# A change to a kernel

A Trainium2 kernel in raw Bass. Each change is traced through the code before it is run; then its result is given, and at the end why.

## The inputs

From the reference program:

~~~python
kernel_name = 'mk_lm_tower_d1_tok_ids1024_r4_27d7bc'
~~~

The reference program's inputs, by name, type and shape:

~~~text
x: int32 [16, 512]
L0_tok_emb_0: float32 [5000, 256]
L0_tok_proj_0: float32 [256, 256]
L0_tok_emb_1: float32 [5000, 64]
L0_tok_proj_1: float32 [256, 64]
L0_tok_emb_2: float32 [15000, 16]
L0_tok_proj_2: float32 [256, 16]
L0_tok_emb_3: float32 [7000, 4]
L0_tok_proj_3: float32 [256, 4]
L0_attn_ln1_w: float32 [256]
L0_attn_ln1_b: float32 [256]
L0_attn_Wqk: float32 [64, 256]
L0_attn_bqk: float32 [64]
L0_attn_Wv: float32 [512, 256]
L0_attn_bv: float32 [512]
L0_attn_Wg: float32 [512, 256]
L0_attn_bg: float32 [512]
L0_attn_Wo: float32 [256, 512]
L0_attn_bo: float32 [256]
L0_attn_ln2_w: float32 [256]
L0_attn_ln2_b: float32 [256]
L0_attn_gamma: float32 [4, 64]
L0_attn_beta: float32 [4, 64]
L0_attn_pos_emb: float32 [65]
L0_ffn_w_router: float32 [256]
L0_ffn_W1: float32 [256, 1024]
L0_ffn_b1: float32 [1024]
L0_ffn_W2: float32 [1024, 256]
L0_ffn_b2: float32 [256]
~~~

## The kernel

This version passes the check below. Parts that the changes do not touch are left out, as marked.

~~~python
from contextlib import ExitStack
import numpy as np
import concourse.bass as bass
from concourse import mybir
ALU = mybir.AluOpType
ACT = mybir.ActivationFunctionType
AX = mybir.AxisListType
F32 = mybir.dt.float32
F32R = mybir.dt.float32r
I32 = mybir.dt.int32
P = 128
BATCHES, SEQ = 16, 512
TILES = SEQ // P
# ... lines 14 to 17 left out
D, DC = 256, 2
QK, GROUP, MAX_REL = 64, 64, 32
H, HC = 512, 4
F, FC = 1024, 8
TOP = 256
EPS = 1e-5
# ... lines 24 to 31 left out
def build(nc, a, out):
    ctx = ExitStack()
    with ctx:
# ... lines 35 to 67 left out
        ln2w_all, ln2b_all, router_all = (all_rows[:, i, :] for i in range(3))
# ... lines 69 to 77 left out
        zT = pair("zT", [P, DC, SEQ])
        stats = [sb(f"stats{i}", [P, TILES, 6]) for i in range(3)]
        mv = [sb(f"mv{i}", [P, TILES, 2]) for i in range(3)]
# ... lines 81 to 84 left out
        gate = sb("gate", [P, HC, SEQ])
        qk_act = gate[:, 0:2, :]
        x2 = gate[:, 2:4, :].rearrange("p a (b d) -> p (a b) d", d=D)
        scaled = sb("scaled", [P, 2, SEQ])
        heads = sb("heads", [P, 2, SEQ])
        lk = sb("lk", [P, TILES, 2, QK], F32R)
        v = sb("v", [P, TILES, H])
        attnT = sb("attnT", [P, TILES, P])
        kv = [sb(name, [P, H], F32R) for name in ("kv_hi_hi", "kv_lo_hi")]
# ... lines 94 to 104 left out
        y_split = [x[:, :, :].rearrange("p c n -> p (c n)").rearrange("p (t d) -> p t d", d=D) for x in zT]
# ... lines 106 to 117 left out
        ps = ctx.enter_context(nc.psum_tensor("ps", [P, 8, 512], F32))
# ... lines 119 to 125 left out
        for name, per in dict(
            rowsT_ps=4, rows_hi=4, rows_lo=4, h_ps=2, h=2, h_plus=1,
            stat0=4, mv0=4, arg0=1, rstd0=1, shift0=1, stat1=4, mv1=4, arg1=1, rstd1=1,
            stat2=4, mv2=4, arg2=1, rstd2=1, shift2=1,
            z=4, zT_ps=4, zT_hi=2, zT_lo=2,
            qk_ps=1, qk=3, scaled=4, rope=6, lq_hi=3, lq_lo=1,
            v_ps=4, v=4, v_hi=4, v_lo=4, gate_ps=4, gate=4,
            lkT_ps=1, lk_hi=1, lk_lo=1, quad_ps=1, pre=2, attn=2,
            kv_ps=4, kv_hi=2, kv_lo=1, out_ps=4, prod=4, gated_hi=4, gated_lo=4,
            wo_ps=2, t2=4, h2=4, y=4, score=4, one_plus=1, base=4,
# ... lines 136 to 171 left out
        def after(eng, name, b, k=None):
            per = PER[name]
            k = per - 1 if k is None else k
            if isinstance(b, int) and b < 0:
                return
            eng.wait_ge(sems[name], b * per + (k + 1))
# ... lines 178 to 197 left out
        def done(ins, name):
            ins.then_inc(sems[name], 1)
# ... lines 200 to 211 left out
        def f32(ap):
            return ap.bitcast(F32)
        def mm3(eng, o, lhs, rhs, start, stop, shared=False):
            eng.matmul(o, lhs[0], rhs[0], start=start, stop=False, skip_group_check=shared)
            eng.matmul(o, lhs[1], rhs[0], start=False, stop=False, skip_group_check=shared)
            return eng.matmul(o, lhs[0], rhs[1], start=False, stop=stop, skip_group_check=shared)
        def both(p, f):
            return f(p[0]), f(p[1])
        def tok(t):
            return slice(P * t, P * t + P)
        def half(t):
            return slice(D * (t % 2), D * (t % 2) + D)
        raw_proj = gate[:, 0:2, :].rearrange("p a n -> p (a n)")[:, 0:EC * D].rearrange("p (c n) -> p c n", c=EC)
# ... lines 225 to 230 left out
        raw_1 = [x.rearrange("p (c n) -> p c n", c=1) for x in rec_half]
        raw_2 = [x.rearrange("p (c n) -> p c n", c=FC // 2) for x in rec_half]
        before = scaled[:, 0, 0:P]
        bv_raw = junk[0:1, :]
        first_row = {"v": heads[:, 0, :], "g": heads[:, 1, :], "qk": scaled[:, 1, 0:P]}
        bo_raw, b2_raw = (h_plus[0:1, i:i + 2, :].rearrange("p a n -> p (a n)") for i in (0, 2))
        SPLIT = dict(proj=1, qk=2, v=3, g=4, o=5, w1=7, w2=9)
# ... lines 238 to 243 stand in the diff
        def _(sp):
            sp.dma_start(ids[:, 0:BATCHES * TILES], a["ids"]).then_inc(s_ids, 16)
            sp.dma_start(raw_proj, a["w_proj"]).then_inc(s_stage["proj"], 16)
            sp.dma_start(early[:, :], a["early"]).then_inc(s_early, 16)
            sp.dma_start(before, a["before"]).then_inc(s_before, 16)
            sp.dma_start(pos_row[:, :], a["pos"]).then_inc(s_pos, 16)
            sp.dma_start(raw_qk, a["w_qk"]).then_inc(s_stage["qk"], 16)
# ... lines 251 to 290 left out
        def _(pool):
# ... lines 292 to 298 left out
            def gather(b, between=None):
# ... lines 300 to 305 left out
                if between:
                    between()
# ... lines 308 to 312 left out
            def root(i, b):
                after(pool, f"arg{i}", b)
                after(pool, ("z", "h2", "base")[i], b - 1)
                done(pool.tensor_tensor(rstd[i][:, :], arg[i][:, :], neg_half[:, :], ALU.pow), f"rstd{i}")
                if i != 1:
                    after(pool, f"rstd{i}", b)
                    done(pool.tensor_tensor(shift[i][:, :], neg_mean[i][:, :], rstd[i][:, :], ALU.mult), f"shift{i}")
                if i == 2:
                    after(pool, "base", b - 1)
# ... lines 322 to 327 stand in the diff
                                        ln2b_all.unsqueeze(1).to_broadcast([P, TILES, D]), ALU.add), "h_plus")
            def scatter(b):
                after(pool, "base", b)
                after(pool, "slot", b)
                after(pool, "weight", b)
                done(pool.tensor_copy(rec[:, :, TOKEN].bitcast(I32), token_rows[:, bass.ds(b * TILES, TILES)]), "token")
                after_apart(pool, ("token", b, 0))
# ... lines 335 to 356 left out
            def step(b, first=False, second=False, last=False):
                if not first:
                    root(2, b - 1)
                if not first and not second:
# ... lines 361 to 369 left out
                if last:
# ... lines 371 to 374 left out
            step(1, second=True)
            with pool.Fori(2, BATCHES - 1) as b:
                step(b)
            step(BATCHES - 1, last=True)
            root(2, BATCHES - 1)
            scatter(BATCHES - 1)
            put_final(BATCHES - 2)
            put_final(BATCHES - 1)
        @block.scalar
        def _(sc):
            def split_hi(k, w, raw):
                if k in ("qk", "v", "g"):
# ... lines 387 to 393 stand in the diff
                else:
                    after(sc, "h_ps", b, 0)
                done(sc.activation(rowsT[0][:, t % 2, :], ps[:, bank, 0:EC * P], ACT.Copy), "rows_hi")
            def switch_table(function):
                sc.activation(table_probe[:, 1:2], table_probe[:, 0:1], function)
            def take_h(b, p, bank=1):
                after(sc, "h_ps", b, p)
                after(sc, "z", b - 1)
                after(sc, "h_plus", b - 1)
                done(sc.activation(h[:, 2 * p:2 * p + 2, :], ps[:, bank, :].rearrange("p (t n) -> p t n", t=2),
                                   ACT.Copy, scale=float(D ** 0.5)), "h")
            def make_z(b, p):
                after(sc, "shift0", b)
                for t in (2 * p, 2 * p + 1):
                    item(sc, "zT_ps", b, t - 2)
                    done(sc.activation(z[:, t % 2, 1:D], h[:, t, 1:D], ACT.Identity, bias=shift[0][:, t:t + 1],
                                       scale=rstd[0][:, t:t + 1]), "z")
            def make_y(b, p):
                after(sc, "shift2", b)
                scattered(sc, b - 1)
                for t in (2 * p, 2 * p + 1):
                    done(sc.activation(y[:, t, :], x2[:, t, :], ACT.Identity, bias=shift[2][:, t:t + 1],
                                       scale=rstd[2][:, t:t + 1]), "y")
            def make_base(b):
# ... lines 418 to 420 left out
                for t in range(TILES):
                    done(sc.activation(base[:, t, :], x2[:, t, :], ACT.Identity, bias=shift[2][:, t:t + 1],
                                       scale=one_plus[:, t:t + 1]), "base")
            def zT_hi(b, p):
                after(sc, "zT_ps", b, 2 * p + 1)
                after(sc, "gate_ps", b - 1)
                done(sc.activation(
                    zT[0][:, :, D * p:D * p + D].rearrange("p c (t x) -> p t c x", x=P),
                    ps[:, p, :].rearrange("p (t c x) -> p t c x", t=2, c=DC), ACT.Copy), "zT_hi")
            def take_qk(b):
                after(sc, "qk_ps", b)
                after(sc, "gated_lo", b - 1)
                done(sc.activation(qk_act[:, 0, :], ps[:, 0, :], ACT.Silu, bias=b_qk), "qk")
                for here, there in ((slice(0, QK), slice(QK, P)), (slice(QK, P), slice(0, QK))):
                    done(sc.activation(qk_act[here, 1, :], ps[there, 0, :], ACT.Silu, bias=b_qk[there, :]), "qk")
# ... lines 436 to 440 left out
                    else:
                        after(sc, "rope", b, 2 if j else 0)
                    done(sc.activation(scaled[:, j, :], qk_act[:, j, :], ACT.Identity,
                                       bias=head_bias[:, 2 * p + j:2 * p + j + 1],
                                       scale=head_gain[:, 2 * p + j:2 * p + j + 1]), "scaled")
            def take_v(b, ts):
# ... lines 447 to 453 stand in the diff
                    after(sc, "scaled", b)
                else:
                    after(sc, "base", b - 1)
                done(sc.activation(gate[:, e, :], ps[:, e % 2, :], ACT.Silu, bias=b_g[:, e:e + 1]), "gate")
            def take_ys(b):
                after(sc, "ys_ps", b)
                done(sc.activation(ys[0][:, :, :], ps[:, 7, :].rearrange("p (c n) -> p c n", c=DC), ACT.Copy), "ys_hi")
            def gelu(b, g):
                after(sc, "ff1_ps", b, g)
                item(sc, "hid_lo", b, g - 2)
                for f in (2 * g, 2 * g + 1):
                    done(sc.activation(act[:, g % 2, TOP * (f % 2):TOP * (f % 2) + TOP], ps[:, 5 + 2 * (g % 2), half(f)],
                                       ACT.Gelu_apprx_tanh, bias=b_1[:, f:f + 1]), "act")
            def hid_hi(b, g):
                after(sc, "act", b, 2 * g + 1)
                after(sc, "ff2_ps", b - 1, g)
                done(sc.activation(hid[0][:, g, :], act[:, g % 2, :], ACT.Copy), "hid_hi")
            def take_lk(b):
                after(sc, "lkT_ps", b)
                after(sc, "kv_ps", b - 1)
                done(sc.activation(lk[:, :, 0, :], ps[:, 3, 0:TILES * QK].rearrange("p (t c) -> p t c", c=QK),
                                   ACT.Copy), "lk_hi")
            def v_hi(b, ts):
                for t in ts:
                    after(sc, "v", b, t)
                    after(sc, "wo_ps", b - 1)
                    done(sc.activation(v_split[0][:, t, :], v[:, t, :], ACT.Copy), "v_hi")
            def gated_hi(b, e):
                after(sc, "prod", b, e)
                after(sc, "kv_ps", b)
                done(sc.activation(gated[0][:, e, :], gate[:, e, :], ACT.Copy), "gated_hi")
            def lq_hi(b):
                after(sc, "rope", b, 2)
                after(sc, "out_ps", b - 1)
                for o in (lq[0][0:QK, :], lq[0][QK:P, :], lq[1][0:QK, :]):
                    done(sc.activation(o, heads[0:QK, 0, :], ACT.Copy), "lq_hi")
            def take_kv(b):
# ... lines 491 to 497 stand in the diff
                done(sc.activation(half_tanh[:, :], score[:, :], ACT.Tanh, scale=0.5 / SCORE_SCALE), "tanh")
            sc.wait_ge(s_pool_set, 5)
            split_hi("proj", w_proj, raw_proj)
            for t in range(TILES):
                rows_hi(0, t, FIRST_ROWS[t])
            for p in range(2):
                take_h(0, p, FIRST_H[p])
            switch_table(ACT.Silu)
            split_hi("qk", w_qk, raw_qk)
            make_z(0, 0)
            make_z(0, 1)
            zT_hi(0, 0)
            zT_hi(0, 1)
# ... lines 511 to 514 left out
            def step(b, first=False, second=False, last=False):
                more = not last
# ... lines 517 to 522 left out
                    make_y(b - 1, 1)
                scale_heads(b, 1)
                if first:
                    split_hi("o", w_o, raw_o)
                    sc.wait_ge(s_stage["w1"], 16 * DC)
                    for c in range(DC):
# ... lines 529 to 555 stand in the diff
                if more:
# ... lines 557 to 566 stand in the diff
                    return
                if first:
                    sc.wait_ge(s_stage["w2"], 16 * 2)
                    for i in range(2):
                        sc.activation(w_2[0][:, bass.ts(i, FC // 2), :], raw_2[i], ACT.Copy).then_inc(s_whi, 1)
# ... lines 572 to 588 stand in the diff
            step(0, first=True)
            step(1, second=True)
            with sc.Fori(2, BATCHES - 1) as b:
                step(b)
            step(BATCHES - 1, last=True)
            make_y(BATCHES - 1, 0)
# ... lines 595 to 597 left out
            sc.activation(y_split[0], y, ACT.Copy).then_inc(s_y_hi, 1)
            router_tanh(BATCHES - 1)
            make_base(BATCHES - 1)
            take_ys(BATCHES - 1)
            for g in range(FC // 2):
                gelu(BATCHES - 1, g)
                hid_hi(BATCHES - 1, g)
        @block.vector
        def _(ve):
# ... lines 607 to 639 left out
            def normal_stats(i, b, p, x):
                for t in (2 * p, 2 * p + 1):
                    done(ve.bn_stats(stats[i][:, t, :], x(t)), f"stat{i}")
                after_apart(ve, (f"stat{i}", b, 2 * p + 1))
                for t in (2 * p, 2 * p + 1):
                    done(ve.bn_aggr(mv[i][:, t, :], stats[i][:, t, :]), f"mv{i}")
            def root_arg(i, b, scale, add):
                after(ve, f"mv{i}", b)
                after(ve, f"rstd{i}", b - 1)
                if i != 1:
# ... lines 650 to 656 stand in the diff
            def h_stats(b, p):
                after(ve, "h", b, p)
                normal_stats(0, b, p, lambda t: h[:, t, :])
                if p == 1:
                    root_arg(0, b, 1.0 + EPS, EPS * EPS)
            def zT_lo(b, p):
                after(ve, "zT_hi", b, p)
                o = zT[1][:, :, D * p:D * p + D].rearrange("p c (t x) -> p t c x", x=P)
                hi = f32(zT[0][:, :, D * p:D * p + D]).rearrange("p c (t x) -> p t c x", x=P)
                done(ve.tensor_tensor(o, ps[:, p, :].rearrange("p (t c x) -> p t c x", t=2, c=DC), hi,
                                      ALU.subtract), "zT_lo")
# ... lines 668 to 676 left out
            def split_lq(b):
                after(ve, "lq_hi", b)
                done(ve.tensor_tensor(lq[1][QK:P, :], heads[0:QK, 0, :], f32(lq[0][0:QK, :]), ALU.subtract), "lq_lo")
            def take_ys(b):
                after(ve, "ys_hi", b)
                done(ve.tensor_tensor(ys[1][:, :, :], ps[:, 7, :].rearrange("p (c n) -> p c n", c=DC), f32(ys[0][:, :, :]),
                                      ALU.subtract), "ys_lo")
# ... lines 684 to 686 left out
            def split_v(b, ts):
                after(ve, "wo_ps", b - 1)
                for t in ts:
                    after(ve, "v_hi", b, t)
                    done(ve.tensor_tensor(v_split[1][:, t, :], v[:, t, :], f32(v_split[0][:, t, :]),
                                          ALU.subtract), "v_lo")
            def result(b):
                after(ve, "ff2_ps", b)
                sel_loaded(ve, b)
                final_put(ve, b - 1)
                for k in range(SLOT_TILES):
                    done(ve.scalar_tensor_tensor(final[:, k, :], ps[:, 6, half(k)], sel[:, k, WEIGHT:WEIGHT + 1],
                                                 sel[:, k, D:2 * D], ALU.mult, ALU.add), "final")
            def take_lk(b):
                after(ve, "lk_hi", b)
                done(ve.tensor_tensor(lk[:, :, 1, :], ps[:, 3, 0:TILES * QK].rearrange("p (t c) -> p t c", c=QK),
                                      f32(lk[:, :, 0, :]), ALU.subtract), "lk_lo")
            def take_quad(b):
                after(ve, "quad_ps", b)
                blocks = [slice(GROUP * g, GROUP * g + GROUP) for g in range(2)]
                for g, r in enumerate(blocks):
                    done(ve.scalar_tensor_tensor(
                        pre[r, :, :], ps[r, 2, :].rearrange("p (t x) -> p t x", x=P)[:, :, r], 1.0 / GROUP,
                        rel_bias[r, :].unsqueeze(1).to_broadcast([GROUP, TILES, GROUP]), ALU.mult, ALU.add), "pre")
            def mask_quad(b):
                after(ve, "out_ps", b - 1)
                blocks = [slice(GROUP * g, GROUP * g + GROUP) for g in range(2)]
                for g, r in enumerate(blocks):
                    after(ve, "pre", b, g)
# ... lines 716 to 727 stand in the diff
                after(ve, "wo_ps", b, p)
# ... lines 729 to 750 stand in the diff
                    after(ve, "y", b, t)
                    item(ve, "score", b, t - 2)
                    done(ve.scalar_tensor_tensor(junk[:, half(t)], y[:, t, :], SCORE_SCALE, router_all, ALU.mult, ALU.mult,
                                                 accum_out=score[:, t:t + 1]), "score")
            def count_higher(b, ts):
                after(ve, "srow_ps", b)
                after(ve, "slot", b - 1)
                for t in ts:
                    room = junk8[:, SEQ * t:SEQ * t + SEQ]
                    earlier = ties[:, SEQ - P - P * t:2 * SEQ - P - P * t]
                    done(ve.scalar_tensor_tensor(room, ps[:, 4, :], score[:, t:t + 1], earlier, ALU.subtract, ALU.is_gt,
                                                 accum_out=rank[:, t:t + 1]), "rank")
            def make_slot(b):
                after(ve, "rank", b)
                scattered(ve, b - 1)
                done(ve.tensor_copy(slot[:, :], rank[:, :]), "slot")
            def make_weight(b):
                after(ve, "tanh", b)
                scattered(ve, b - 1)
                done(ve.tensor_scalar(rec[:, :, WEIGHT], half_tanh[:, :], 0.5, 0.5, ALU.mult, ALU.add), "weight")
            ve.wait_ge(s_early, 16)
            ve.wait_ge(s_before, 16)
            ve.tensor_scalar(head_gain[0:QK, 2:4], head_gain[0:QK, 2:4], 1.0 / SEQ, None, ALU.mult).then_inc(s_set, 1)
            ve.tensor_scalar(head_bias[0:QK, 2:4], head_bias[0:QK, 2:4], 1.0 / SEQ, None, ALU.mult).then_inc(s_set, 1)
# ... lines 775 to 785 left out
            for t in range(TILES):
                rows_lo(0, t, FIRST_ROWS[t])
            h_stats(0, 0)
            h_stats(0, 1)
# ... lines 790 to 794 left out
            zT_lo(0, 0)
            zT_lo(0, 1)
# ... lines 797 to 801 left out
            ve.wait_ge(s_attn_set, 1)
            ve.wait_ge(s_rel, 16 * 2)
            def step(b, first=False, second=False, last=False):
                more = not last
                rope(b, 0)
                if first:
# ... lines 808 to 852 stand in the diff
                if last:
                    take_ys(b - 1)
                    wo_stats(b, 0)
                    wo_stats(b, 1)
                    split_hidden(b - 1, 0)
                    tail2(b, 0)
                    tail2(b, 1)
                    split_hidden(b - 1, 1)
                    split_hidden(b - 1, 2)
                    return
# ... lines 863 to 879 stand in the diff
                step(b)
            step(BATCHES - 1, last=True)
            scores(BATCHES - 1, 0)
            scores(BATCHES - 1, 1)
            split_hidden(BATCHES - 2, 3)
            ve.wait_ge(s_y_hi, 1)
            ve.tensor_tensor(y_split[1], y, f32(y_split[0]), ALU.subtract).then_inc(s_y_lo, 1)
            after(ve, "h_ps", BATCHES - 1)
            for t in range(TILES):
                count_higher(BATCHES - 1, (t,))
                after(ve, "rank", BATCHES - 1, t)
                ve.tensor_scalar(picks[t], slots, rank[:, t:t + 1], None, ALU.is_equal).then_inc(s_pick, 1)
            make_slot(BATCHES - 1)
            make_weight(BATCHES - 1)
            result(BATCHES - 2)
            take_ys(BATCHES - 1)
            for g in range(FC // 2):
                split_hidden(BATCHES - 1, g)
            result(BATCHES - 1)
        @block.tensor
        def _(pe):
            def bias_products(k):
# ... lines 902 to 905 left out
                if k == "g":
                    for e in range(HC):
                        for c in range(DC):
                            m = pe.matmul(ps[:, 4, e:e + 1], raw_g[:, c, tok(e)], ln1_b[:, c:c + 1],
                                          start=(c == 0), stop=(c == 1))
                if k == "v":
# ... lines 912 to 923 stand in the diff
            def embed_mm(b, t, bank=1):
                after(pe, "rows_lo", b, t)
                if t == 0:
                    after(pe, "gate", b - 1)
                if t == 2 and bank == 1:
                    after(pe, "h", b, 0)
                for c in range(EC):
                    m = mm3(pe, ps[:, bank, half(t)], both(rowsT, lambda x: x[:, t % 2, tok(c)]),
                            both(w_proj, lambda x: x[:, c, :]), c == 0, c == EC - 1)
                if t % 2:
                    done(m, "h_ps")
            def z_T(b, p):
                after(pe, "rows_lo", b)
                after(pe, "h", b)
                for t in (2 * p, 2 * p + 1):
                    after(pe, "z", b, t)
                    for c in range(DC):
                        m = pe.transpose(ps[:, t // 2, D * (t % 2) + P * c:D * (t % 2) + P * c + P],
                                         z[:, t % 2, tok(c)], ident)
                    done(m, "zT_ps")
            def qk(b):
                after(pe, "zT_lo", b)
                for c in range(DC):
                    m = mm3(pe, ps[:, 0, :], both(w_qk, lambda x: x[:, c, :]),
                            both(zT, lambda x: x[:, c, :]), c == 0, c == 1)
                done(m, "qk_ps")
            def vs(b, ts):
                after(pe, "prod", b - 1)
# ... lines 952 to 960 stand in the diff
                if e < 2:
                    after(pe, "qk", b)
                else:
                    after(pe, "gate", b, e - 2)
                for c in range(DC):
# ... lines 966 to 973 stand in the diff
                        m = pe.transpose(ps[:, 7, TOP * c + P * k:TOP * c + P * k + P], sel[:, k, tok(c)], ident)
                done(m, "ys_ps")
            def picked(b):
                pe.wait_ge(s_y_hi, 1)
                pe.wait_ge(s_y_lo, 1)
                after(pe, "act", b - 1)
                for c in range(DC):
                    for t in range(TILES):
                        pe.wait_ge(s_pick, t + 1)
                        for i in range(2):
                            m = pe.matmul(ps[:, 7, TOP * c:TOP * c + TOP], y_split[i][:, t, tok(c)], picks[t],
                                          start=(t == 0 and i == 0), stop=(t == TILES - 1 and i == 1))
                done(m, "ys_ps")
            def ff1(b, g):
# ... lines 988 to 992 left out
                for f in (2 * g, 2 * g + 1):
                    for c in range(DC):
                        m = mm3(pe, ps[:, 5 + 2 * (g % 2), half(f)], both(w_1, lambda x: x[:, c, tok(f)]),
                                both(ys, lambda x: x[:, c, :]), c == 0, c == 1)
                done(m, "ff1_ps")
            def ff2(b, gs):
                for g in gs:
                    after(pe, "hid_lo", b, g)
                    if g == 0:
                        after(pe, "final", b - 1)
                        pe.matmul(ps[:, 6, :], ones[:, :], b2_rows[:, :], start=True, stop=False, skip_group_check=True)
                    for f in (2 * g, 2 * g + 1):
                        for k in range(SLOT_TILES):
                            slots = slice(TOP * (f % 2) + P * k, TOP * (f % 2) + P * k + P)
                            for i, j in ((0, 0), (1, 0), (0, 1)):
                                m = pe.matmul(ps[:, 6, half(k)], hid[i][:, g, slots], w_2[j][:, f, :],
                                              start=False, stop=(f == FC - 1 and j == 1),
                                              skip_group_check=True)
                    done(m, "ff2_ps")
            def quad(b):
                after(pe, "rope", b)
                after(pe, "v", b)
                for t in range(TILES):
                    m = pe.matmul(ps[:, 2, tok(t)], heads[QK:P, 1, tok(t)], heads[QK:P, 0, tok(t)],
                                  start=True, stop=True)
                done(m, "quad_ps")
                for t in range(TILES):
                    m = pe.transpose(ps[:, 3, QK * t:QK * t + QK], heads[0:QK, 1, tok(t)], ident[0:QK, 0:QK])
                done(m, "lkT_ps")
            def kvs(b):
                after(pe, "lk_lo", b)
                for t in range(TILES):
                    after(pe, "v_lo", b, t)
                    pe.matmul(ps[:, 3, :], lk[:, t, :, :], v_split[0][:, t, :], start=(t == 0), stop=(t == TILES - 1),
                              skip_group_check=True)
                    m = pe.matmul(ps[0:QK, 3, :], lk[:, t, 0, :], v_split[1][:, t, :], start=False,
                                  stop=(t == TILES - 1), skip_group_check=True)
                    done(m, "kv_ps")
            def outs(b, e):
                bank = 2 if e % 2 == 0 else 4
# ... lines 1033 to 1038 stand in the diff
                if e >= 2:
                    after(pe, "prod", b, e - 2)
                for i in range(2):
                    pe.matmul(ps[:, bank, :], kv[i][:, tok(e)], lq[i][:, :], start=(i == 0), stop=False,
                              skip_group_check=True)
                for t in range(TILES):
                    m = pe.matmul(ps[:, bank, tok(t)], v[:, t, tok(e)], attnT[:, t, :],
                                  start=False, stop=True, skip_group_check=True)
                done(m, "out_ps")
            def project(b, p):
                after(pe, "gated_lo", b)
                pe.matmul(ps[:, 3 + p, :], ones[:, :], bo_rows[:, :], start=True, stop=False, skip_group_check=True)
                for t in (2 * p, 2 * p + 1):
                    for e in range(HC):
                        m = mm3(pe, ps[:, 3 + t // 2, half(t)], both(gated, lambda x: x[:, e, tok(t)]),
                                both(w_o, lambda x: x[:, e, :]), False, e == HC - 1, shared=True)
                    if t % 2:
                        done(m, "wo_ps")
            def score_row(b):
                after(pe, "score", b)
                after(pe, "t2", b)
                for t in range(TILES):
                    m = pe.transpose(ps[:, 4, tok(t)], score[:, t:t + 1].to_broadcast([P, P]), ident)
                done(m, "srow_ps")
# ... lines 1063 to 1067 left out
            for t in range(TILES):
                rows_T(0, t, FIRST_ROWS[t])
# ... lines 1070 to 1074 left out
            embed_mm(0, 0, FIRST_H[0])
            embed_mm(0, 1, FIRST_H[0])
            bias_products("qk")
            embed_mm(0, 2, FIRST_H[1])
            embed_mm(0, 3, FIRST_H[1])
            bias_products("g")
            bias_products("v")
            z_T(0, 0)
            z_T(0, 1)
            pe.wait_ge(s_wlo, SPLIT["qk"])
            def step(b, first=False, second=False, last=False):
                more = not last
                qk(b)
                if first:
                    pe.wait_ge(s_set, 9)
# ... lines 1090 to 1126 stand in the diff
                    for g in (1, 2, 3):
# ... lines 1128 to 1137 stand in the diff
                if first:
# ... lines 1139 to 1151 stand in the diff
                    ff2(b - 1, (0,))
            step(0, first=True)
            step(1, second=True)
            with pe.Fori(2, BATCHES - 1) as b:
                step(b)
            step(BATCHES - 1, last=True)
            score_row(BATCHES - 1)
            ff2(BATCHES - 2, (2, 3))
# ... lines 1160 to 1162 left out
            ff2(BATCHES - 1, range(FC // 2))
def constants():
    half = QK // 2
    inv = (np.float32(10000.0) ** (-np.arange(half, dtype=np.float32) / np.float32(half))).astype(np.float32)
# ... lines 1167 to 1175 left out
def kernel(**inputs):
# ... lines 1177 to 1191 left out
    def swap(x):
        return np.concatenate([x[QK // 2:], x[:QK // 2]])
# ... lines 1194 to 1241 left out
~~~

## The check

Each version is built for the chip and then run in the instruction-level simulator with its race detector on. The run must end, and the outputs must be finite and agree with the reference within bounds. A version can fail by a data race, a semaphore race, a deadlock, NaN or inf, wrong values, a read of memory that it has not written, or a refusal by the build. The simulator fills memory that was never written with NaN and refuses most reads of bytes that still belong to an earlier tile.

## Change 1, to the kernel above

~~~diff
--- before.py
+++ after.py
@@ -238,6 +238,7 @@
         SCALED = dict(qk=DC, v=2 * DC + 1, g=3 * DC + 1)
         N_CONST = 16 * 5
         FIRST_ROWS, FIRST_H = (0, 5, 6, 7), (1, 2)
+        ROWS_BANK, V_BANK = (7, 0, 7, 0), (2, 3, 5, 7)
         WARMING = 16
         block = ctx.enter_context(nc.Block())
         @block.sync
@@ -322,6 +323,7 @@
                     done(pool.tensor_tensor(one_plus[:, :], rstd[2][:, :], one[:, :], ALU.add), "one_plus")
             def add_ln2b(b):
                 after(pool, "rope", b)
+                after(pool, "v_lo", b)
                 after(pool, "h", b)
                 after(pool, "h2", b - 1)
                 done(pool.tensor_tensor(h_plus[:, :, :], h[:, :, :],
@@ -387,7 +389,8 @@
                     sc.wait_ge(s_scaled, SCALED[k])
                 sc.wait_ge(s_stage[k], 16)
                 sc.activation(w[0][:, :, :], raw, ACT.Copy).then_inc(s_whi, 1)
-            def rows_hi(b, t, bank=0):
+            def rows_hi(b, t, bank=None):
+                bank = ROWS_BANK[t] if bank is None else bank
                 after(sc, "rowsT_ps", b, t)
                 if t < 2:
                     after(sc, "h_ps", b - 1)
@@ -447,7 +450,7 @@
                 for t in ts:
                     after(sc, "v_ps", b, t)
                     after(sc, "out_ps", b - 1)
-                    done(sc.activation(v[:, t, :], ps[:, 2 + t % 2, :], ACT.Silu), "v")
+                    done(sc.activation(v[:, t, :], ps[:, V_BANK[t], :], ACT.Silu), "v")
             def take_gate(b, e):
                 after(sc, "gate_ps", b, e)
                 if e < 2:
@@ -491,7 +494,8 @@
                 after(sc, "kv_ps", b)
                 after(sc, "out_ps", b - 1)
                 done(sc.activation(kv[0][:, :], ps[:, 3, :], ACT.Copy), "kv_hi")
-                done(sc.activation(kv[1][QK:P, :], ps[0:QK, 3, :], ACT.Copy), "kv_hi")
+                after(sc, "kv_hi", b, 0)
+                done(sc.activation(kv[1][QK:P, :], f32(kv[0][0:QK, :]), ACT.Copy), "kv_hi")
             def router_tanh(b):
                 after(sc, "score", b)
                 after(sc, "weight", b - 1)
@@ -529,27 +533,27 @@
                         sc.activation(w_1[0][:, c:c + 1, :], raw_1[c], ACT.Copy).then_inc(s_whi, 1)
                 take_v(b, (2, 3))
                 v_hi(b, (2, 3))
+                take_gate(b, 0)
                 lq_hi(b)
-                take_gate(b, 0)
                 take_gate(b, 1)
+                take_lk(b)
                 if not first:
                     router_tanh(b - 1)
                     make_base(b - 1)
-                take_lk(b)
+                if more:
+                    rows_hi(b + 1, 0)
                 take_gate(b, 2)
                 take_gate(b, 3)
                 if more:
-                    rows_hi(b + 1, 0)
+                    rows_hi(b + 1, 1)
                 take_kv(b)
+                gated_hi(b, 0)
+                if more:
+                    take_h(b + 1, 0)
+                    rows_hi(b + 1, 2)
+                gated_hi(b, 1)
                 if not first:
                     switch_table(ACT.Gelu_apprx_tanh)
-                if more:
-                    rows_hi(b + 1, 1)
-                gated_hi(b, 0)
-                if more:
-                    rows_hi(b + 1, 2)
-                    take_h(b + 1, 0)
-                gated_hi(b, 1)
                 if more:
                     rows_hi(b + 1, 3)
                 gated_hi(b, 2)
@@ -557,10 +561,10 @@
                     if not first:
                         take_ys(b - 1)
                     take_h(b + 1, 1)
+                    gated_hi(b, 3)
                 if last:
                     take_ys(b - 1)
-                gated_hi(b, 3)
-                if last:
+                    gated_hi(b, 3)
                     for g in range(FC // 2):
                         gelu(b - 1, g)
                         hid_hi(b - 1, g)
@@ -572,17 +576,18 @@
                 if not first:
                     gelu(b - 1, 0)
                     hid_hi(b - 1, 0)
+                    gelu(b - 1, 1)
                 make_z(b + 1, 0)
                 if not first:
-                    gelu(b - 1, 1)
                     hid_hi(b - 1, 1)
                 zT_hi(b + 1, 0)
-                make_z(b + 1, 1)
                 if not first:
                     gelu(b - 1, 2)
                     hid_hi(b - 1, 2)
+                make_z(b + 1, 1)
+                zT_hi(b + 1, 1)
+                if not first:
                     gelu(b - 1, 3)
-                zT_hi(b + 1, 1)
                 switch_table(ACT.Silu)
                 if not first:
                     hid_hi(b - 1, 3)
@@ -650,7 +655,8 @@
                     after(ve, f"shift{i}", b - 1)
                     ve.tensor_scalar(neg_mean[i][:, :], mv[i][:, :, 0], -1.0, None, ALU.mult)
                 done(ve.tensor_scalar(arg[i][:, :], mv[i][:, :, 1], scale, add, ALU.mult, ALU.add), f"arg{i}")
-            def rows_lo(b, t, bank=0):
+            def rows_lo(b, t, bank=None):
+                bank = ROWS_BANK[t] if bank is None else bank
                 after(ve, "rows_hi", b, t)
                 done(ve.tensor_tensor(rowsT[1][:, t % 2, :], ps[:, bank, 0:EC * P], f32(rowsT[0][:, t % 2, :]),
                                       ALU.subtract), "rows_lo")
@@ -716,12 +722,13 @@
                     done(ve.scalar_tensor_tensor(attnT[r, :, r], pre[r, :, :], 0.0, pre[r, :, :],
                                                  ALU.max, ALU.mult), "attn")
             def split_kv(b):
-                after(ve, "kv_hi", b)
+                after(ve, "kv_hi", b, 0)
                 done(ve.tensor_tensor(kv[1][0:QK, :], ps[0:QK, 3, :], f32(kv[0][0:QK, :]), ALU.subtract), "kv_lo")
-            def take_out(b, e):
+            def gate_out(b, e):
                 after(ve, "out_ps", b, e)
                 after(ve, "gate", b, e)
                 done(ve.tensor_tensor(gate[:, e, :], ps[:, 2 if e % 2 == 0 else 4, :], gate[:, e, :], ALU.mult), "prod")
+            def split_gated(b, e):
                 after(ve, "gated_hi", b, e)
                 done(ve.tensor_tensor(gated[1][:, e, :], gate[:, e, :], f32(gated[0][:, e, :]), ALU.subtract), "gated_lo")
             def wo_stats(b, p):
@@ -729,22 +736,21 @@
                 normal_stats(1, b, p, lambda t: ps[:, 3 + p, half(t)])
                 if p == 1:
                     root_arg(1, b, 1.0, EPS)
-            def tail2(b, p, between=None):
+            def tail2(b, p, pairs=1):
                 after(ve, "rstd1", b)
                 after(ve, "h_plus", b)
-                for t in (2 * p, 2 * p + 1):
-                    done(ve.scalar_tensor_tensor(x2[:, t, :], ps[:, 3 + p, half(t)], mv[1][:, t, 0:1], ln2w_all,
+                for t in range(2 * p, 2 * p + 2 * pairs):
+                    done(ve.scalar_tensor_tensor(x2[:, t, :], ps[:, 3 + t // 2, half(t)], mv[1][:, t, 0:1], ln2w_all,
                                                  ALU.subtract, ALU.mult), "t2")
-                for t in (2 * p, 2 * p + 1):
+                for t in range(2 * p, 2 * p + 2 * pairs):
                     after(ve, "t2", b, t)
                     done(ve.scalar_tensor_tensor(x2[:, t, :], x2[:, t, :], rstd[1][:, t:t + 1], h_plus[:, t, :],
                                                  ALU.mult, ALU.add), "h2")
-                if between:
-                    between()
-                after(ve, "h2", b, 2 * p + 1)
-                normal_stats(2, b, p, lambda t: x2[:, t, :])
-                if p == 1:
-                    root_arg(2, b, 1.0, EPS)
+                for q in range(p, p + pairs):
+                    after(ve, "h2", b, 2 * q + 1)
+                    normal_stats(2, b, q, lambda t: x2[:, t, :])
+                    if q == 1:
+                        root_arg(2, b, 1.0, EPS)
             def scores(b, p):
                 after(ve, "tanh", b - 1)
                 for t in (2 * p, 2 * p + 1):
@@ -808,45 +814,53 @@
                     split_row(bo_rows, bo_raw, 2)
                     split_row(b2_rows, b2_raw, 4)
                     split_lo("o", w_o, raw_o)
-                split_v(b, (0, 1))
+                split_v(b, (0,))
                 if not first:
                     scores(b - 1, 0)
+                split_v(b, (1,))
+                if not first:
                     scores(b - 1, 1)
+                if not first and not second:
+                    result(b - 2)
                 rope(b, 1)
                 if first:
                     for c in range(DC):
                         split_half_lo("w1", c, both(w_1, lambda x: x[:, c:c + 1, :]), raw_1[c])
-                if not first and not second:
-                    result(b - 2)
-                split_v(b, (2, 3))
+                split_v(b, (2,))
+                if not first:
+                    count_higher(b - 1, (0,))
+                split_v(b, (3,))
+                if not first:
+                    count_higher(b - 1, (1, 2, 3))
+                    make_weight(b - 1)
+                    make_slot(b - 1)
+                take_lk(b)
+                take_quad(b)
                 split_lq(b)
-                take_quad(b)
-                if not first:
-                    count_higher(b - 1, (0, 1))
-                take_lk(b)
-                if not first:
-                    count_higher(b - 1, (2, 3))
-                    make_slot(b - 1)
-                    make_weight(b - 1)
                 if more:
                     rows_lo(b + 1, 0)
                 mask_quad(b)
+                if more:
+                    rows_lo(b + 1, 1)
                 split_kv(b)
-                if more:
-                    rows_lo(b + 1, 1)
-                take_out(b, 0)
+                gate_out(b, 0)
+                gate_out(b, 1)
+                split_gated(b, 0)
                 if more:
                     rows_lo(b + 1, 2)
-                take_out(b, 1)
+                gate_out(b, 2)
+                if more:
+                    h_stats(b + 1, 0)
+                split_gated(b, 1)
                 if more:
                     rows_lo(b + 1, 3)
-                    h_stats(b + 1, 0)
-                take_out(b, 2)
-                if more:
-                    if not first:
-                        take_ys(b - 1)
+                gate_out(b, 3)
+                if more and not first:
+                    take_ys(b - 1)
+                split_gated(b, 2)
+                if more:
                     h_stats(b + 1, 1)
-                take_out(b, 3)
+                split_gated(b, 3)
                 if first:
                     for i in range(2):
                         split_half_lo("w2", i, both(w_2, lambda x: x[:, bass.ts(i, FC // 2), :]), raw_2[i])
@@ -863,17 +877,16 @@
                 if not first:
                     split_hidden(b - 1, 0)
                 wo_stats(b, 0)
+                zT_lo(b + 1, 0)
                 if not first:
                     split_hidden(b - 1, 1)
-                zT_lo(b + 1, 0)
                 wo_stats(b, 1)
                 if not first:
                     split_hidden(b - 1, 2)
                 zT_lo(b + 1, 1)
-                tail2(b, 0)
+                tail2(b, 0, pairs=2)
                 if not first:
                     split_hidden(b - 1, 3)
-                tail2(b, 1)
             step(0, first=True)
             step(1, second=True)
             with ve.Fori(2, BATCHES - 1) as b:
@@ -912,12 +925,16 @@
                     for c in range(DC):
                         m = pe.matmul(ps[0:1, 5, :], ln1_b[:, c:c + 1], raw_v[:, c, :], start=(c == 0), stop=(c == 1))
                 m.then_inc(s_raw_used, 1)
-            def rows_T(b, t, bank=0):
+            def rows_T(b, t, bank=None):
                 pe.wait_ge(gathered[t], (b + 1) * 16)
-                if t == 0:
-                    after(pe, "gate", b - 1, 2)
-                elif bank == 0:
-                    after(pe, "rows_lo", b, t - 1)
+                if bank is None:
+                    bank = ROWS_BANK[t]
+                    if t == 0:
+                        after(pe, "v", b - 1)
+                    elif t == 1:
+                        after(pe, "gate", b - 1, 2)
+                    else:
+                        after(pe, "rows_lo", b, t - 2)
                 for c in range(EC):
                     m = pe.transpose(ps[:, bank, tok(c)], rows[:, t, tok(c)], ident)
                 done(m, "rowsT_ps")
@@ -952,9 +969,9 @@
                 after(pe, "t2", b - 1, 1)
                 for t in ts:
                     if t >= 2:
-                        after(pe, "v", b, t - 2)
+                        after(pe, "act", b - 2, 2 * t + 1)
                     for c in range(DC):
-                        m = mm3(pe, ps[:, 2 + t % 2, :], both(zT, lambda x: x[:, c, tok(t)]),
+                        m = mm3(pe, ps[:, V_BANK[t], :], both(zT, lambda x: x[:, c, tok(t)]),
                                 both(w_v, lambda x: x[:, c, :]), c == 0, c == 1)
                     done(m, "v_ps")
             def gates(b, e):
@@ -966,8 +983,10 @@
                     m = mm3(pe, ps[:, e % 2, :], both(w_g, lambda x: x[:, c, tok(e)]),
                             both(zT, lambda x: x[:, c, :]), c == 0, c == 1)
                 done(m, "gate_ps")
-            def selected_T(b):
+            def selected_T(b, more=True):
                 sel_loaded(pe, b)
+                if more:
+                    after(pe, "rows_lo", b + 2, 2)
                 after(pe, "act", b - 1)
                 for c in range(DC):
                     for k in range(SLOT_TILES):
@@ -1033,6 +1052,7 @@
                 if e == 1:
                     after(pe, "rank", b - 1)
                 if e == 0:
+                    after(pe, "kv_hi", b)
                     after(pe, "kv_lo", b)
                     after(pe, "lq_lo", b)
                     after(pe, "attn", b)
@@ -1090,37 +1110,38 @@
                     pe.wait_ge(s_wlo, SPLIT["v"])
                 vs(b, (0, 1))
                 if not first and not second:
-                    ff2(b - 2, (1,))
+                    ff2(b - 2, (1, 2))
                 if first:
                     pe.wait_ge(s_wlo, SPLIT["g"])
-                vs(b, (2, 3))
+                vs(b, (2,))
                 if not first and not second:
-                    ff2(b - 2, (2, 3))
+                    ff2(b - 2, (3,))
+                vs(b, (3,))
                 gates(b, 0)
                 gates(b, 1)
+                if not first:
+                    score_row(b - 1)
                 quad(b)
-                if not first:
-                    score_row(b - 1)
                 gates(b, 2)
+                if more:
+                    rows_T(b + 1, 0)
                 gates(b, 3)
-                if more:
-                    rows_T(b + 1, 0)
                 kvs(b)
                 if more:
+                    rows_T(b + 1, 1)
                     embed_mm(b + 1, 0)
-                    rows_T(b + 1, 1)
+                    rows_T(b + 1, 2)
+                    embed_mm(b + 1, 1)
                 outs(b, 0)
-                if more:
-                    embed_mm(b + 1, 1)
-                    rows_T(b + 1, 2)
                 outs(b, 1)
                 if more:
-                    embed_mm(b + 1, 2)
                     rows_T(b + 1, 3)
                 outs(b, 2)
+                if more:
+                    embed_mm(b + 1, 2)
+                outs(b, 3)
                 if last:
-                    outs(b, 3)
-                    selected_T(b - 1)
+                    selected_T(b - 1, more=False)
                     ff1(b - 1, 0)
                     project(b, 0)
                     project(b, 1)
@@ -1128,10 +1149,9 @@
                         ff1(b - 1, g)
                     ff2(b - 1, (0, 1))
                     return
+                if not first:
+                    selected_T(b - 1)
                 embed_mm(b + 1, 3)
-                if not first:
-                    selected_T(b - 1)
-                outs(b, 3)
                 if not first:
                     ff1(b - 1, 0)
                     ff1(b - 1, 1)
@@ -1139,13 +1159,13 @@
                     pe.wait_ge(s_wlo, SPLIT["o"])
                     pe.wait_ge(s_bias, 6)
                 project(b, 0)
+                z_T(b + 1, 0)
                 if not first:
                     ff1(b - 1, 2)
-                z_T(b + 1, 0)
                 project(b, 1)
+                z_T(b + 1, 1)
                 if not first:
                     ff1(b - 1, 3)
-                z_T(b + 1, 1)
                 if second:
                     pe.wait_ge(s_wlo, SPLIT["w2"])
                 if not first:
~~~

### Trace

1. The hunks, in order.
 - ROWS_BANK (7,0,7,0) and V_BANK (2,3,5,7) are added.
 - Pool `add_ln2b` gains `after(pool, "v_lo", b)`.
 - ACT: `rows_hi` and `take_v` use the tables. The second `take_kv` copy reads kv[0] instead of PSUM bank 3. `take_gate`, `take_lk`, `rows_hi`, `take_h`, `gated_hi`, `gelu` and `make_z` are reordered.
 - DVE: `rows_lo` uses the table and `split_kv` waits on kv_hi item 0. `take_out` is split into `gate_out` and `split_gated`, `tail2` takes `pairs`, and the step is reordered.
 - PE: `rows_T`, `vs` and `selected_T` get new waits, `outs` waits on kv_hi, and the step is reordered.

2. Bank 5, tile 2 of v. `vs` now waits `after(pe, "act", b - 2, 2 * t + 1)`. For t=2 this is act item 5. `gelu` makes two act items per g, so item 5 ends g=2, the last reader of bank 5 (`5 + 2 * (g % 2)`). At b=2 the wait is 0*8+6=6. At b=0 and 1 the index is negative and returns. At b=0 the earlier contents are FIRST_ROWS tile 1 and the v bias row. `embed_mm` waited for rows_lo, and `s_wlo` at SPLIT["v"] stands before `vs`, after the split weight that takes that row. At b=1 the earlier contents are v_ps(0,2), and `after(pe, "prod", b - 1)` lies behind `quad`, which waited v(0). Ordered.

3. Bank 7, tile 3 of v. Act item 7 ends g=3, the last ff1 reader in bank 7. Next, `rows_T(b+1, 0)` writes bank 7 behind `after(pe, "v", b - 1)`, which is v(b), all four items. `rows_T(b+1, 2)` waits rows_lo(b+1,0), and rows_lo follows rows_hi, so both readers are done. `selected_T(b-1)` then waits `rows_lo` at (b-1)+2 = b+1, item 2. At step 1 that is rows_lo(2,2), and at step 14 it is rows_lo(15,2), both produced. In the last step `more=False`, and bank 7 holds only v(15,3), read before `quad` went on. ff1 for g=1 follows the ys use; its wait lines are left out but unchanged.

4. Bank 0. `rows_T(b+1, 1)` waits gate(b,2), the last read of gates e=0 and 2. `rows_T(b+1, 3)` waits rows_lo(b+1,1). `z_T` waits all rows_lo. Bank 1: embed tile 0 waits all gate(b), tile 2 waits h(b+1,0), and z_T waits h. Calls with FIRST_ROWS pass an explicit bank, so rows_T needs no wait there.

5. Banks 2, 3 and 4. Can `quad` overwrite v tiles 0 and 1? It waits v(b). `score_row` writes bank 4 after t2(b-1) and score(b-1). outs e=1 waits rank(b-1). `project` waits gated_lo, which lies behind every prod. `vs` tile 1 waits t2(b-1,1), the last read of bank 3. All closed.

6. kv. ACT waits its own kv_hi item 0 before reading `f32(kv[0][0:QK, :])`, so the same-engine read is fenced. The value is the rounded high part, which a second Copy leaves alone, as before. DVE `split_kv` writes kv[1][0:QK] while ACT writes kv[1][QK:P], which are disjoint. Could `outs` start before the second ACT copy? `after(pe, "kv_hi", b)` waits for both items. The bank conflict described in the Trainium skill's PSUM page cannot arise in bank 3, since ACT's only PSUM read there precedes item 0.

7. `gate_out` and `split_gated`. `split_gated(b,e)` waits gated_hi(e), which waited prod(e), so the Vector read-after-write that the VectorE page warns about has a semaphore. `tail2` with pairs=2 covers t=0..3, banks 3+t//2 = 3,3,4,4, and h2 waits t2 of the same t. Statistics for q=0,1 wait h2 items 1 and 3. With pairs=1 in the last step the ranges are (0,1) and (2,3).

8. Deadlock, front half of a middle step.
 - PE: qk, v0, v1, ff2(b-2; 1,2), v2, ff2(3), v3, gates 0 and 1, score_row, quad.
 - DVE: v_lo0, scores, v_lo1, scores, result(b-2), rope, v_lo2, count 0.
 - result needs ff2 item 3, whose hid_lo came in the previous step. count 0 needs srow, which needs scores, already done. v_lo3 needs v_hi3, which ACT can do.
 - `make_weight` needs tanh, now after ACT `take_lk`. That needs quad, hence rope(b) and v(b), both earlier than count on DVE. No cycle.
 - Pool `add_ln2b(b)` needs v_lo(b), which needs only root(2,b-1) from Pool plus older work. Pool's step order is partly left out, yet v_lo needs no gather of b+1.

9. Deadlock, middle half.
 - ACT: rows_hi0, gates 2 and 3, rows_hi1, take_kv, gated_hi0, take_h0, rows_hi2, gated_hi1, rows_hi3, gated_hi2, take_ys, take_h1, gated_hi3.
 - PE: rows_T0, kvs, rows_T1, embed0, rows_T2, embed1, outs0, outs1, rows_T3, outs2, embed2, outs3, selected_T, embed3.
 - embed1 needs rows_lo1, which DVE does before split_kv. outs0 needs kv_lo. outs2 needs prod0. embed2 needs rows_lo2, behind split_gated0 and rows_hi2, which need prod0 and embed1.
 - outs3 needs prod1. gate_out2 needs only outs2. DVE take_ys needs selected_T, which needs rows_lo2, done earlier. embed3 needs rows_lo3, before gate_out3. No cycle.

10. Deadlock, tail.
 - PE: ff1 0,1, project0, z_T0, ff1 2, project1, z_T1, ff1 3.
 - ACT: gelu0, hid0, gelu1, make_z0, hid1, zT_hi0, gelu2, hid2, make_z1, zT_hi1, gelu3.
 - gelu2 needs hid_lo0, DVE's first item. gelu3 needs hid_lo1, before wo_stats1. wo_stats1 needs project1, reachable once act0 frees bank 5. zT_lo1 precedes tail2 and needs only z_T1. Closed.

11. SBUF reuse. rows_hi tile 2 waits h_ps(b+1,0), so rowsT slot 0 is free. take_gate(b,0) waits scaled(b) before overwriting qk_act. take_gate 2 and 3 wait base(b-1) before overwriting x2. take_h(b+1) waits h_plus(b). count_higher moves ahead of take_quad and take_lk. junk8's placement is left out, but the old order had count_higher both before and after take_lk, and between take_quad's write of pre and mask_quad's read, so overlap with those is ruled out. Step 0's new h_plus wait runs through the w_1 staging, whose DMA issue is left out.

12. Every moved PSUM use traced has a wait that covers its last reader, directly or through a later instruction, and no cycle appears. The riskiest new access is v tile 3 and rows tiles 0 and 2 sharing bank 7 with ys and ff1. It is closed by act item 7, v(b), and rows_lo(b+1,2) in `selected_T`. The forecast is that the version passes, with some risk left in unseen aliases and Pool order.

Verdict before the run: it passes the check (chance of passing: 85 in 100).

### Result

The version passed the check. It also gave the right result on a Trainium2 chip.

## Why change 1 passed

A near version failed with a data race:

~~~text
PsumBankConflict: PSUM bank conflict (core 0): DVE READ(ps) and the earlier Activation READ(ps) both use PSUM bank 3, partitions 0-31, and nothing orders them: the earlier instruction is Activation instruction #47 and engine DVE is only synchronized with Activation instructions through #46.
Prior Instruction I-575 : ACT Activation out=[dt.float32r@kv_lo_hi_set+32768:[[512, 64], [1, 512]]] in=[dt.float32@ps_set+1536:[[4096, 64], [1, 512]], 0, 1, 0] func=ActivationFunctionType.Copy  update:S[s_kv_hi]++1
[cut]
~~~

From that version to this one:

~~~diff
--- before.py
+++ after.py
@@ -495,5 +495,6 @@
                 after(sc, "out_ps", b - 1)
                 done(sc.activation(kv[0][:, :], ps[:, 3, :], ACT.Copy), "kv_hi")
-                done(sc.activation(kv[1][QK:P, :], ps[0:QK, 3, :], ACT.Copy), "kv_hi")
+                after(sc, "kv_hi", b, 0)
+                done(sc.activation(kv[1][QK:P, :], f32(kv[0][0:QK, :]), ACT.Copy), "kv_hi")
             def router_tanh(b):
                 after(sc, "score", b)
~~~

`split_kv` now waits only for the first of two "kv_hi" items: `after(ve, "kv_hi", b, 0)`, that is, a count of 2b+1. Once that is met, DVE reads `ps[0:QK, 3, :]` while ACT may still run its second `take_kv` copy.

In the near version that copy still read `ps[0:QK, 3, :]`. Its message shows this pair. The prior ACT Copy has a 64-partition input from `ps` and updates `s_kv_hi`. It is Activation #47, while DVE is synchronized only through #46. Both read bank 3, partitions 0-31. The kernel before the change waited for both items, so its second PSUM read had ended.

Here the second copy reads `f32(kv[0][0:QK, :])` in SBUF, behind `after(sc, "kv_hi", b, 0)`. The only bank 3 read inside `take_kv` is therefore item 0, which DVE waits for. ACT writes `kv[1][QK:P, :]` and DVE writes `kv[1][0:QK, :]`, which are disjoint. `outs` waits for both "kv_hi" items and for "kv_lo".

The deciding rule comes from the Trainium skill's PSUM page and from the message: two engines must not access one bank and quadrant unordered, even when both only read. The version passed in the simulator and on the chip. The near version on a chip is not run.

The trace in hindsight. Step 6 decided it.

- Step 6, "ACT's only PSUM read there precedes item 0": ACT also reads bank 3 in `take_v` tile 1 and in `take_lk`, and the `take_kv` read is item 0 itself. Those two are closed by `quad` waiting on "v" and by `kvs` waiting on "lk_lo".
- Step 8, "both earlier than count on DVE": "rope" is on DVE, but "v" is produced by ACT.
- Step 9, "gate_out2 needs only outs2": it also waits for gate(b,2).
- Step 10, "needs only z_T1": `zT_lo` waits for "zT_hi", which ACT issues behind gelu2, hid2 and make_z1. Those need hid_lo0 and ff1 2, both earlier, so no cycle follows.

Steps 2, 3, 8, 10 and 11 rest partly on left-out lines: the v bias row, ff1's waits, Pool's order, and the alias of `junk8`, which step 11 inferred. The passing runs showed no fault from these doubts.

To carry over. When a wait is shortened from all items of a semaphore to the first, list what the later items' instructions still read and write. A PSUM read of the same bank and quadrant by another engine must be moved or ordered, even against a read.
